# Pool queue during the edge-message gather loop: a small instruction after each indirect gather, with a scratch word in the `bn` area

A Trainium2 kernel in raw Bass, reviewed for correctness before it was run.

## The reference

~~~python
import numpy as np
import jax
import jax.numpy as jnp
def _softmax(x, axis=-1):
    return jax.nn.softmax(x, axis=axis)
def _gelu(x):
    return jax.nn.gelu(x, approximate=True)
def _silu(x):
    return jax.nn.silu(x)
def _sigmoid(x):
    return jax.nn.sigmoid(x)
def _layernorm(x, axis=-1, eps=1e-05):
    m = jnp.mean(x, axis=axis, keepdims=True)
    v = jnp.var(x, axis=axis, keepdims=True)
    return (x - m) / jnp.sqrt(v + eps)
def _scatter_add(tgt, idx, src, axis=0):
    return tgt.at[idx].add(src)
def _segment_sum(src, seg, n):
    return jax.ops.segment_sum(src, seg, n)
kernel_name = 'mk_gps_d1_gnn_r32_a1e355'
def setup_inputs(seed: int=0):
    np.random.seed(seed)
    _w = jnp.asarray
    def _rec_inputs():
        import jax
        import jax.numpy as jnp
        _gk = jax.random.key(seed)
        x = -0.0002117 + 1 * jax.random.normal(jax.random.fold_in(_gk, 1), (3125, 256), jnp.float32)
        src = jax.random.randint(jax.random.fold_in(_gk, 2), (50000,), 0, 3125, jnp.int32)
        dst = jax.random.randint(jax.random.fold_in(_gk, 3), (50000,), 0, 3125, jnp.int32)
        _o = jnp.argsort(dst, stable=True)
        src = src[_o]
        dst = dst[_o]
        edge_weight = jax.random.uniform(jax.random.fold_in(_gk, 12), (50000,), jnp.float32, 0.0, 1)
        return (x, src, dst, edge_weight)
    x, src, dst, edge_weight = _rec_inputs()
    def _L0_gnn_setup():
        import jax, jax.numpy as jnp
        import numpy as np
        N = 3125
        E = 100000
        F_IN = 256
        F_OUT = 256
        key = jax.random.key(seed)
        k1, k2, k3, k4, k5 = jax.random.split(key, 5)
        x = jax.random.normal(k1, (N, F_IN), dtype=jnp.float32)
        edge_row = jax.random.randint(k2, (E,), 0, N, dtype=jnp.int32)
        edge_col = jax.random.randint(k3, (E,), 0, N, dtype=jnp.int32)
        edge_val = jax.random.uniform(k4, (E,), dtype=jnp.float32)
        W = jax.random.normal(k5, (2 * F_IN, F_OUT), dtype=jnp.float32) * (1.0 / np.sqrt(2 * F_IN))
        b = jnp.zeros((F_OUT,), dtype=jnp.float32)
        return {'x': x, 'edge_row': edge_row, 'edge_col': edge_col, 'edge_val': edge_val, 'W': W, 'b': b}
    _L0_gnn_all = _L0_gnn_setup()
    _L0_gnn_in = {k: v for k, v in _L0_gnn_all.items() if k in ('W', 'b')}
    del _L0_gnn_all
    def _L0_mix_setup():
        import jax, jax.numpy as jnp
        import numpy as np
        C_CURV = 1.0
        MIN_NORM = 1e-15
        BALL_EPS = 1e-05
        ATT_EPS = 1e-15
        DIM = 32
        def _norm(x):
            return jnp.clip(jnp.linalg.norm(x, axis=-1, keepdims=True), MIN_NORM)
        def proj(x, c):
            maxnorm = (1.0 - BALL_EPS) / jnp.sqrt(c)
            n = _norm(x)
            return jnp.where(n > maxnorm, x / n * maxnorm, x)
        def expmap0(u, c):
            sc = jnp.sqrt(c)
            n = _norm(u)
            return jnp.tanh(sc * n) * u / (sc * n)
        def logmap0(p, c):
            sc = jnp.sqrt(c)
            n = _norm(p)
            return jnp.arctanh(jnp.clip(sc * n, -1.0 + 1e-07, 1.0 - 1e-07)) * p / (sc * n)
        def mobius_add(x, y, c):
            x2 = jnp.sum(x * x, -1, keepdims=True)
            y2 = jnp.sum(y * y, -1, keepdims=True)
            xy = jnp.sum(x * y, -1, keepdims=True)
            num = (1 + 2 * c * xy + c * y2) * x + (1 - c * x2) * y
            den = 1 + 2 * c * xy + c * c * x2 * y2
            return num / jnp.clip(den, MIN_NORM)
        def conv1d(x, w, pad, groups=1):
            return jax.lax.conv_general_dilated(x, w, (1,), [(pad, pad)], dimension_numbers=('NCH', 'OIH', 'NCH'), feature_group_count=groups)
        def batchnorm(x, gamma, beta):
            mean = jnp.mean(x, axis=(0, 2), keepdims=True)
            var = jnp.var(x, axis=(0, 2), keepdims=True)
            xn = (x - mean) * jax.lax.rsqrt(var + 1e-05)
            return gamma[None, :, None] * xn + beta[None, :, None]
        def _reference_tuple_inner(x, w_qkv, bn_gamma, bn_beta, w_dw, w_pw, w_res, b_res):
            c = C_CURV
            h = logmap0(proj(x, c), c)
            h = jnp.transpose(h, (1, 2, 0))
            h = conv1d(h, w_qkv, pad=2)
            h = batchnorm(h, bn_gamma, bn_beta)
            h = jax.nn.relu(jnp.transpose(h, (2, 0, 1)))
            qkv = proj(expmap0(h, c), c)
            t = jnp.transpose(logmap0(proj(qkv, c), c), (1, 2, 0))
            s = conv1d(t, w_dw, pad=2, groups=t.shape[1])
            s = conv1d(s, w_pw, pad=0, groups=t.shape[1] // DIM)
            cat = jnp.concatenate([t, s], axis=1)
            ai = proj(expmap0(jnp.transpose(cat, (2, 0, 1)), c), c)
            t2 = logmap0(proj(ai, c), c)
            L, N, C2 = t2.shape
            g = C2 // (3 * DIM)
            qkv3 = jnp.transpose(t2, (1, 2, 0)).reshape(N, g, 3 * DIM, L)
            q, k, v = jnp.split(qkv3, 3, axis=2)
            q = jax.nn.relu(q)
            k = jax.nn.relu(k)
            vk = jnp.einsum('ngdl,ngel->ngde', v, k)
            out = jnp.einsum('ngde,ngdl->ngdl', vk, q)
            out = out / (jnp.sum(v, -1, keepdims=True) + ATT_EPS)
            out = jnp.transpose(out.reshape(N, g * DIM, L), (2, 0, 1))
            fx_h = proj(expmap0(out, c), c)
            ft = jnp.transpose(logmap0(proj(fx_h, c), c), (1, 2, 0))
            ft = conv1d(ft, w_res, pad=0) + b_res[None, :, None]
            fx = proj(expmap0(jnp.transpose(ft, (2, 0, 1)), c), c)
            residual = mobius_add(fx, x, c)
            return (fx, residual)
        key = jax.random.key(seed)
        ks = jax.random.split(key, 6)
        L, N, C, TD = (64, 16, 256, 256)
        x = jax.random.normal(ks[0], (L, N, C), jnp.float32) * 0.05
        w_qkv = jax.random.normal(ks[1], (3 * TD, C, 5), jnp.float32) / np.sqrt(C * 5)
        bn_gamma = jnp.ones((3 * TD,), jnp.float32)
        bn_beta = jnp.zeros((3 * TD,), jnp.float32)
        w_dw = jax.random.normal(ks[2], (3 * TD, 1, 5), jnp.float32) / np.sqrt(5.0)
        w_pw = jax.random.normal(ks[3], (3 * TD, DIM, 1), jnp.float32) / np.sqrt(DIM)
        w_res = jax.random.normal(ks[4], (C, 2 * TD, 1), jnp.float32) / np.sqrt(2 * TD)
        b_res = jnp.zeros((C,), jnp.float32)
        return {'x': x, 'w_qkv': w_qkv, 'bn_gamma': bn_gamma, 'bn_beta': bn_beta, 'w_dw': w_dw, 'w_pw': w_pw, 'w_res': w_res, 'b_res': b_res}
    _L0_mix_all = _L0_mix_setup()
    _L0_mix_in = {k: v for k, v in _L0_mix_all.items() if k in ('w_qkv', 'bn_gamma', 'bn_beta', 'w_dw', 'w_pw', 'w_res', 'b_res')}
    del _L0_mix_all
    def _L0_ffn_setup():
        import jax, jax.numpy as jnp
        import numpy as np
        TOP_K = 2
        LN_EPS = 1e-05
        key = jax.random.key(seed)
        ks = jax.random.split(key, 8)
        B, S, D, E, H = (16, 1024, 256, 8, 1024)
        x = jax.random.normal(ks[0], (B, S, D), dtype=jnp.float32)
        Wr = jax.random.normal(ks[1], (D, E), dtype=jnp.float32) * 0.1
        br = jnp.zeros((E,), dtype=jnp.float32)
        ln_g = jnp.ones((E, D), dtype=jnp.float32)
        ln_b = jnp.zeros((E, D), dtype=jnp.float32)
        W1 = jax.random.normal(ks[2], (E, D, H), dtype=jnp.float32) * (1.0 / np.sqrt(D))
        b1 = jnp.zeros((E, H), dtype=jnp.float32)
        W2 = jax.random.normal(ks[3], (E, H, D), dtype=jnp.float32) * (1.0 / np.sqrt(H))
        b2 = jnp.zeros((E, D), dtype=jnp.float32)
        return {'x': x, 'Wr': Wr, 'br': br, 'ln_g': ln_g, 'ln_b': ln_b, 'W1': W1, 'b1': b1, 'W2': W2, 'b2': b2}
    _L0_ffn_all = _L0_ffn_setup()
    _L0_ffn_in = {k: v for k, v in _L0_ffn_all.items() if k in ('Wr', 'br', 'ln_g', 'ln_b', 'W1', 'b1', 'W2', 'b2')}
    del _L0_ffn_all
    return {'x': x, 'src': src, 'dst': dst, 'edge_weight': edge_weight, 'L0_gnn_W': _L0_gnn_in['W'], 'L0_gnn_b': _L0_gnn_in['b'], 'L0_mix_w_qkv': _L0_mix_in['w_qkv'], 'L0_mix_bn_gamma': _L0_mix_in['bn_gamma'], 'L0_mix_bn_beta': _L0_mix_in['bn_beta'], 'L0_mix_w_dw': _L0_mix_in['w_dw'], 'L0_mix_w_pw': _L0_mix_in['w_pw'], 'L0_mix_w_res': _L0_mix_in['w_res'], 'L0_mix_b_res': _L0_mix_in['b_res'], 'L0_ffn_Wr': _L0_ffn_in['Wr'], 'L0_ffn_br': _L0_ffn_in['br'], 'L0_ffn_ln_g': _L0_ffn_in['ln_g'], 'L0_ffn_ln_b': _L0_ffn_in['ln_b'], 'L0_ffn_W1': _L0_ffn_in['W1'], 'L0_ffn_b1': _L0_ffn_in['b1'], 'L0_ffn_W2': _L0_ffn_in['W2'], 'L0_ffn_b2': _L0_ffn_in['b2']}
def reference(x, src, dst, edge_weight, L0_gnn_W, L0_gnn_b, L0_mix_w_qkv, L0_mix_bn_gamma, L0_mix_bn_beta, L0_mix_w_dw, L0_mix_w_pw, L0_mix_w_res, L0_mix_b_res, L0_ffn_Wr, L0_ffn_br, L0_ffn_ln_g, L0_ffn_ln_b, L0_ffn_W1, L0_ffn_b1, L0_ffn_W2, L0_ffn_b2):
    import jax
    import jax.numpy as jnp
    def _L0_gnn_ref(x, edge_row, edge_col, edge_val, W, b):
        import jax, jax.numpy as jnp
        import numpy as np
        N = 3125
        E = 100000
        F_IN = 256
        F_OUT = 256
        gathered = edge_val[:, None] * x[edge_col]
        support = jax.ops.segment_sum(gathered, edge_row, num_segments=N)
        h = jnp.concatenate([x, support], axis=1)
        out = h @ W + b
        return jax.nn.relu(out)
    def _L0_mix_ref(x, w_qkv, bn_gamma, bn_beta, w_dw, w_pw, w_res, b_res):
        import jax, jax.numpy as jnp
        import numpy as np
        C_CURV = 1.0
        MIN_NORM = 1e-15
        BALL_EPS = 1e-05
        ATT_EPS = 1e-15
        DIM = 32
        def _norm(x):
            return jnp.clip(jnp.linalg.norm(x, axis=-1, keepdims=True), MIN_NORM)
        def proj(x, c):
            maxnorm = (1.0 - BALL_EPS) / jnp.sqrt(c)
            n = _norm(x)
            return jnp.where(n > maxnorm, x / n * maxnorm, x)
        def expmap0(u, c):
            sc = jnp.sqrt(c)
            n = _norm(u)
            return jnp.tanh(sc * n) * u / (sc * n)
        def logmap0(p, c):
            sc = jnp.sqrt(c)
            n = _norm(p)
            return jnp.arctanh(jnp.clip(sc * n, -1.0 + 1e-07, 1.0 - 1e-07)) * p / (sc * n)
        def mobius_add(x, y, c):
            x2 = jnp.sum(x * x, -1, keepdims=True)
            y2 = jnp.sum(y * y, -1, keepdims=True)
            xy = jnp.sum(x * y, -1, keepdims=True)
            num = (1 + 2 * c * xy + c * y2) * x + (1 - c * x2) * y
            den = 1 + 2 * c * xy + c * c * x2 * y2
            return num / jnp.clip(den, MIN_NORM)
        def conv1d(x, w, pad, groups=1):
            return jax.lax.conv_general_dilated(x, w, (1,), [(pad, pad)], dimension_numbers=('NCH', 'OIH', 'NCH'), feature_group_count=groups)
        def batchnorm(x, gamma, beta):
            mean = jnp.mean(x, axis=(0, 2), keepdims=True)
            var = jnp.var(x, axis=(0, 2), keepdims=True)
            xn = (x - mean) * jax.lax.rsqrt(var + 1e-05)
            return gamma[None, :, None] * xn + beta[None, :, None]
        def _reference_tuple_inner(x, w_qkv, bn_gamma, bn_beta, w_dw, w_pw, w_res, b_res):
            c = C_CURV
            h = logmap0(proj(x, c), c)
            h = jnp.transpose(h, (1, 2, 0))
            h = conv1d(h, w_qkv, pad=2)
            h = batchnorm(h, bn_gamma, bn_beta)
            h = jax.nn.relu(jnp.transpose(h, (2, 0, 1)))
            qkv = proj(expmap0(h, c), c)
            t = jnp.transpose(logmap0(proj(qkv, c), c), (1, 2, 0))
            s = conv1d(t, w_dw, pad=2, groups=t.shape[1])
            s = conv1d(s, w_pw, pad=0, groups=t.shape[1] // DIM)
            cat = jnp.concatenate([t, s], axis=1)
            ai = proj(expmap0(jnp.transpose(cat, (2, 0, 1)), c), c)
            t2 = logmap0(proj(ai, c), c)
            L, N, C2 = t2.shape
            g = C2 // (3 * DIM)
            qkv3 = jnp.transpose(t2, (1, 2, 0)).reshape(N, g, 3 * DIM, L)
            q, k, v = jnp.split(qkv3, 3, axis=2)
            q = jax.nn.relu(q)
            k = jax.nn.relu(k)
            vk = jnp.einsum('ngdl,ngel->ngde', v, k)
            out = jnp.einsum('ngde,ngdl->ngdl', vk, q)
            out = out / (jnp.sum(v, -1, keepdims=True) + ATT_EPS)
            out = jnp.transpose(out.reshape(N, g * DIM, L), (2, 0, 1))
            fx_h = proj(expmap0(out, c), c)
            ft = jnp.transpose(logmap0(proj(fx_h, c), c), (1, 2, 0))
            ft = conv1d(ft, w_res, pad=0) + b_res[None, :, None]
            fx = proj(expmap0(jnp.transpose(ft, (2, 0, 1)), c), c)
            residual = mobius_add(fx, x, c)
            return (fx, residual)
        return _reference_tuple_inner(x, w_qkv, bn_gamma, bn_beta, w_dw, w_pw, w_res, b_res)[0]
    def _L0_ffn_ref(x, Wr, br, ln_g, ln_b, W1, b1, W2, b2):
        import jax, jax.numpy as jnp
        import numpy as np
        TOP_K = 2
        LN_EPS = 1e-05
        B, S, D = x.shape
        N = B * S
        xt = x.reshape(N, D)
        logits = xt @ Wr + br
        probs = jax.nn.softmax(logits, axis=-1)
        top_p, top_idx = jax.lax.top_k(probs, TOP_K)
        weights = top_p / top_p.sum(axis=-1, keepdims=True)
        mu = xt.mean(axis=-1, keepdims=True)
        var = ((xt - mu) ** 2).mean(axis=-1, keepdims=True)
        xn = (xt - mu) * jax.lax.rsqrt(var + LN_EPS)
        xe = xn[None, :, :] * ln_g[:, None, :] + ln_b[:, None, :]
        h = jax.nn.gelu(jnp.einsum('end,edh->enh', xe, W1) + b1[:, None, :], approximate=False)
        y = jnp.einsum('enh,ehd->end', h, W2) + b2[:, None, :]
        y_tok = jnp.transpose(y, (1, 0, 2))
        sel = jnp.take_along_axis(y_tok, top_idx[:, :, None], axis=1)
        out = (weights[:, :, None] * sel).sum(axis=1)
        return out.reshape(B, S, D)
    xn = _layernorm(x, axis=-1)
    x = x + _L0_gnn_ref(xn, src, dst, edge_weight, L0_gnn_W, L0_gnn_b) + _L0_mix_ref(xn[None], L0_mix_w_qkv, L0_mix_bn_gamma, L0_mix_bn_beta, L0_mix_w_dw, L0_mix_w_pw, L0_mix_w_res, L0_mix_b_res)[0]
    x = x + _L0_ffn_ref(_layernorm(x, axis=-1)[None], L0_ffn_Wr, L0_ffn_br, L0_ffn_ln_g, L0_ffn_ln_b, L0_ffn_W1, L0_ffn_b1, L0_ffn_W2, L0_ffn_b2)[0]
    return x
_drawn_inputs = setup_inputs
def setup_inputs(seed=0):
    import zlib
    import numpy as np
    out = dict(_drawn_inputs(seed))
    spreads = {'L0_gnn_b': (0.0, 0.1),
     'L0_mix_bn_gamma': (1.0, 0.6),
     'L0_mix_bn_beta': (0.0, 1.265),
     'L0_mix_b_res': (0.0, 0.292),
     'L0_ffn_br': (0.0, 0.1),
     'L0_ffn_ln_g': (1.0, 0.2),
     'L0_ffn_ln_b': (0.0, 0.1),
     'L0_ffn_b1': (0.0, 0.1),
     'L0_ffn_b2': (0.0, 0.1)}
    factors = {'L0_mix_w_dw': 4.081, 'L0_mix_w_pw': 3.925}
    for name, (base, spread) in spreads.items():
        noise = np.random.default_rng([zlib.crc32(name.encode()), seed]).standard_normal(out[name].shape)
        drawn = base * np.exp(spread * noise) if base else spread * noise
        out[name] = jnp.asarray(drawn.astype(out[name].dtype))
    for name, factor in factors.items():
        out[name] = (out[name] * factor).astype(out[name].dtype)
    return out
~~~

## The kernel before

This version passed the check below.

Parts that the change does not touch are left out, as marked.

~~~python
from contextlib import ExitStack
import numpy as np
import concourse.bass as bass
from concourse import mybir
ALU = mybir.AluOpType
ACT = mybir.ActivationFunctionType
AX = mybir.AxisListType.X
F32 = mybir.dt.float32
BF16 = mybir.dt.bfloat16
F16 = mybir.dt.float16
I32 = mybir.dt.int32
I16 = mybir.dt.int16
ds = bass.ds
N, C, E = 3125, 256, 50000
T = 125
NT = N // T
EC = E // T
KC = 20
NK = EC // KC
GE = 32
NQ = GE
NF = 4
CODE = 0x1000
ROW = 0xFFF
TOP = 0x3000
LOW = 0x3FFF
EG = 8
BG = 128 // GE
KG = (KC * T + 2 * NT * (GE - 1)) // GE
assert NK * KC == EC and KG <= 128
GM = (EC * T + NT * (GE - 1)) // GE
EB = -(-GM // BG)
SB = -(-GM // EG)
EU = SB + NT - 1
EN = 2 * EU
UP = 228
RS = 8
RL = 3
BQ = 100
assert SB <= 2 * BQ and EU <= UP and UP % 12 == 0
SPARE = 2 * BQ * EG
MID = float(KG * GE // 2)
Q3 = 768
OC = Q3 // 128
NG = 16
TC = 500
NE, H = 8, 1024
TB = (2 * N + NE * 127) // 128
ZG = NE + 2
ZW = C + ZG
LA = [0, 3, 6, 9, 12, 13]
LN_ = 3
WIDE = 6
ROUND = 12582912.0
CEIL = 127.0 / 128 - 0.5 + 1.0 / 256
FLOOR = -0.5 + 1.0 / 256
SR = 8
YB = 5
AHEAD = 10
EARLY = 3
G0 = OC * 7
G1 = G0 + 9
GT = 16
GH = 6
SEG = NT + 3
# ... lines 66 to 69 left out
LN_EPS = 1e-5
MAXNORM = float(np.float32(1.0 - 1e-5))
REACH = float(np.arctanh(np.float64(MAXNORM)))
MIN_NORM = 1e-15
ATT_EPS = 1e-15
GR = 2 * RS
# ... lines 76 to 95 left out
def build(nc, io):
    with ExitStack() as ctx:
        def sb(name, shape, dt=F32):
            return ctx.enter_context(nc.sbuf_tensor(name, shape, dt))
        def sem(name):
            return ctx.enter_context(nc.semaphore(name))
        A = sb("arena_a", [128, OC * N])
        CC = sb("arena_c", [128, NT * C + 2 * N + GR * C])
        D = sb("arena_d", [128, 4 * H])
        ED = sb("arena_e", [128, 4 * H])
        X = sb("x", [128, NT, C])
# ... lines 107 to 119 left out
        HC = A[:, :].rearrange("p (j n) -> p j n", j=OC)
        W1 = A[:, 0:NE * 2 * H].rearrange("p (e k h) -> p e k h", e=NE, k=2)
        b2s = A[:, NE * 2 * H:NE * 2 * H + NE * C].rearrange("p (e c) -> p e c", e=NE)
        ACC = CC[0:T, 2 * N:2 * N + NT * C].rearrange("p (t c) -> p t c", t=NT)
        S = CC[:, 0:2 * N]
        HT = S.rearrange("p (k n) -> p k n", k=2)
        R = CC[:, NT * C + 2 * N:]
# ... lines 127 to 149 left out
        tile_c = cut(EC // 2, BF16)[0:T, :]
        pc = cut(EC)[0:T, :]
        e_q = cut(EC // 2, BF16)[0:T, :]
        member = A[0:T, NT * EC:NT * EC + NT * EC // 2].bitcast(BF16).rearrange("p (t c k) -> p t c k", t=NT, c=KC)
        cut = cutter(A)
        hotq = [cut(NQ * KC // 2, BF16)[0:T, :].rearrange("p (a q c) -> p a q c", q=NQ, c=2) for _ in range(2)]
        hotf = [cut(NF * NQ * KC // 2, BF16)[0:T, :].rearrange("p (a n c) -> p a n c", n=NF * NQ, c=2) for _ in range(2)]
        cut = cutter(A[:, 15000:])
        src_i, dst_i = [cut(EC, I32)[0:T, :] for _ in range(2)]
        w_e, src_f, tile_f, e1 = [cut(EC)[0:T, :] for _ in range(4)]
        w_bits = w_e.bitcast(I32)
        zero = S[:, 3750:3750 + SPARE // BQ * GE * NF // 2]
        cut = cutter(A[:, 15000:])
        hotp = [cut(64 * KC, BF16)[0:T, :].rearrange("p (a n c) -> p a n c", n=128, c=4) for _ in range(2)]
        hb = [cut(C)[0:T, :] for _ in range(2)]
        ybuf = [cut(C)[0:T, :] for _ in range(2)] + [R[0:T, 2700 + C * s:2700 + C * s + C] for s in range(YB - 2)]
        cut = cutter(ED)
        field = cut(NF * EC // 2, BF16)[0:T, :].rearrange("p (f c) -> p f c", f=NF)
        iota_c = cut(128 * 4 // 2, BF16)[0:T, :].rearrange("p (n c) -> p n c", c=4)
        staged = cut(NK * GE * NF // 2)
        ebase = staged[0:T, 0:NT * NK // 2].bitcast(F16)
        stage = staged.bitcast(BF16).rearrange("p (k n) -> p k n", k=NK)
        didx = cut(NK, I32)
        keep_on = cut((NK - 1) * NT // 2 + 1, BF16)[:, 0:(NK - 1) * NT].rearrange("p (k t) -> p k t", t=NT)
        carry = [cut(GE * NF // 2, BF16)[0:NT, :] for _ in range(2)]
        gfirst_t = cut(NK)[0:NT, :]
        cut = cutter(ED[:, 3700:])
        trow, srow, nrow = [cut(n, I32) for n in (UP // 4, UP // 3, UP // 3)]
        cut = cutter(A[:, 11500:])
        iota_u, ubase, usb = [cut(UP) for _ in range(3)]
        ustep, ufrac, uneed = [cut(UP // 2, BF16)[0:NT, :] for _ in range(3)]
        usel = cut(UP, BF16).rearrange("p (q u) -> p q u", q=2)
        udiag = cut(3 * NT)[0:NT, :].rearrange("p (k t) -> p k t", k=3)
        ucol = cut(3)[0:NT, :]
        utile, uneed_f, upack = [cut(UP)[0:1, :] for _ in range(3)]
        place_hot = A[0:NT, 10000:10000 + NK * 64].bitcast(BF16).rearrange("p (k n) -> p k n", k=NK)
        cut = cutter(ED)
        recs_raw = cut(4 * 128 * NF // 2, BF16)[0:BQ, :].rearrange("p (q e f) -> p q e f", q=2, f=NF)
        wcols = cut(2 * UP)
        gix = cut(4 * BQ, I32)
        rowb = cut(UP, BF16)
        cut = cutter(ED)
        code = [cut(2 * UP, I32) for _ in range(2)]
        code += [a[:, 0:2 * UP].bitcast(I32) for a in (ED[:, 2108:2656], ED[:, 2656:3656])]
        cut = cutter(ED)
        hot = [cut(T * 4, BF16).rearrange("p (n c) -> p n c", c=8) for _ in range(2)]
        cut = cutter(ED[:, 2656:])
        sel = [cut(T) for _ in range(SR)]
        cut = cutter(R)
        cut(2 * EC)
        gcmp = cut(NK * NT).rearrange("p (k t) -> p k t", k=NK)
        in_tile, in_chunk = [cut(NT * NK) for _ in range(2)]
        assert 2 * EC + 3 * NK * NT <= 2700
        cut = cutter(R[:, GR * C - 256:])
        ident_b, tri_b, ones_b = [cut(64, BF16) for _ in range(3)]
        ident_h = cut(64, F16)
        cut = cutter(R)
        pa, pb = [cut(EC)[0:T, :] for _ in range(2)]
        cut = cutter(R)
        bits = [cut(EC, I32)[0:T, :] for _ in range(3)] + [w_bits]
        codes = [field[:, f, :].bitcast(I16) for f in range(NF)]
        e_p = bn[0:T, 40:40 + EC // 2].bitcast(BF16)
        cut = cutter(D)
        ng, gcum, gcum2, gfirst, koff, delta = [cut(NT * NK) for _ in range(6)]
        tot_b = cut(NT * NK // 2, BF16)[0:T, :]
        dest, over_, spare, keep = [cut(NK) for _ in range(4)]
        dumped = cut(NK)
        nblk, bcum = [cut(NT) for _ in range(2)]
        u3 = cut(3 * NT).rearrange("p (k t) -> p k t", k=3)
        ucum = cut(NT)
        cut = cutter(D)
        wq = cut(2 * Q3).rearrange("p (k c) -> p k c", k=2)
        bd = cut(OC * 128).rearrange("p (j c) -> p j c", j=OC)
        wres = cut(4 * C).rearrange("p (k c) -> p k c", k=4)
        bres = cut(C)[0:T, :]
        iota_g = D[:, 4096 - T * 4:4096].bitcast(BF16).rearrange("p (n c) -> p n c", c=8)
        cut = cutter(D)
        oT = [cut(500).rearrange("p (k n) -> p k n", k=4) for _ in range(2)]
        osq = cut(512)[0:T, :]
        cut = cutter(bn)
        dw, gamma, beta, bna, bnb, bnt = [cut(OC) for _ in range(6)]
        bst = cut(42 * OC).rearrange("p (j i k) -> p j i k", j=OC, i=7)
        bmv = cut(2 * OC).rearrange("p (j k) -> p j k", j=OC)
        cut = cutter(S)
        ab = [cut(2 * Q3)[0:T, :] for _ in range(2)]
        den = [cut(512)[0:T, :] for _ in range(2)]
        rden, vr = [cut(512)[0:T, :] for _ in range(2)]
        o = [cut(512)[0:T, :] for _ in range(2)]
        ksum = cut(NG)[0:T, :]
        cut = cutter(D)
        zT = [cut(2 * T).rearrange("p (k n) -> p k n", k=2) for _ in range(2)]
        cut = cutter(D)
        lists = [cut(LN_ * 256, BF16)[0:T, :].rearrange("p (a n c) -> p a n c", a=LN_, c=4) for _ in range(2)]
        owner = [cut(LN_ * 6 * TB, BF16)[0:T, :].rearrange("p (a f b c) -> p a f b c", a=LN_, f=3, c=4) for _ in range(2)]
        iota_4 = cut(256, BF16)[0:T, :].rearrange("p (n c) -> p n c", c=4)
        slot_p, slot_q, tile_b = [cut(2 * LA[-1], BF16)[0:T, :] for _ in range(3)]
        late = cut(64, BF16)[0:T, 0:T]
        emin = cut(NE)[0:T, :]
        cut = cutter(D)
        gel = [cut(H) for _ in range(2)]
        W1b = [a.rearrange("p (k h) -> p k h", k=2) for a in (D[:, 2 * H:4 * H], ED[:, 0:2 * H])]
        xsb = [ED[:, 2880 + ZW * s:2880 + ZW * s + ZW] for s in range(4)]
        cut = cutter(node)
        xeT = [cut(2 * 128).rearrange("p (k n) -> p k n", k=2) for _ in range(2)]
        ysb = [cut(C) for _ in range(2)]
        cut = cutter(ED)
        lg, oh1, oh2, cand, t1, t2 = [cut(200)[0:T, :].rearrange("p (t e) -> p t e", t=NT) for _ in range(6)]
        cs, pos, logit0 = [cut(200)[0:T, :] for _ in range(3)]
        m1, m2, i1, i2, e21, den1 = [cut(NT)[0:T, :] for _ in range(6)]
        sl = cut(2 * NT)[0:T, :].rearrange("p (t c) -> p t c", t=NT)
        bexp, bend, adj8 = [cut(NE)[0:T, :] for _ in range(3)]
        bcmp = cut(TB * NE)[0:1, :].rearrange("p (b e) -> p b e", b=TB)
        brow = cut(TB)[0:1, :]
        slot_b = sl.rearrange("p t c -> p (t c)")
        slot_f = cut(2 * NT)[0:T, :]
        wrap = cut(200)[0:T, :]
        msum_b = cut(100, BF16)[0:T, :]
        assert NE * 2 * H + NE * C <= OC * N
        cut = cutter(bn)
        fetch, home = [cut(TB, I32) for _ in range(2)]
        lcol, ocol = [cut(TB) for _ in range(2)]
        gates = sb("gates", [128, ZG * NT])[0:T, :].rearrange("p (t e) -> p t e", t=NT)
        rz, zbias = gates[:, :, NE], gates[:, :, NE + 1]
        wcol = cut(4)
        pone, ppad = [cut(1) for _ in range(2)]
        expert_row = CC[:, NE * 8 * C:NE * 8 * C + TB].bitcast(I32)
        ps = ctx.enter_context(nc.psum_tensor("ps", [128, 8, 512], F32))
        psf = ps[:, :, :].rearrange("p b n -> p (b n)")
        def unit_sums(u):
            return ps[0:T, 6 + u % 2, 0:C]
        ld_src, ld_edges, ld_w, ld_bd = sem("ld_src"), sem("ld_edges"), sem("ld_w"), sem("ld_bd")
        ld_x = [sem(f"ld_x{u}") for u in range(5)]
        ld_g = sem("ld_g")
        zeroed, bd_zeroed = sem("zeroed"), sem("bd_zeroed")
        filled = sem("filled")
        pool_c = sem("pool_c")
        dve_step, pool_step = sem("dve_step"), sem("pool_step")
        row_in = sem("row_in")
        row_out = sem("row_out")
        act_go = sem("act_go")
        mix_added, m_gb = sem("mixing_added"), sem("m_gb")
        mixed = sem("mixed")
        ft_ready, f2_ready = sem("ft_ready"), sem("f2_ready")
        e_tile, e_mem, e_pairs, e_field = sem("edge_tiles"), sem("edge_members"), sem("edge_pairs"), sem("edge_fields")
        e_part, e_read, e_place = sem("edge_partial_groups"), sem("edge_places_read"), sem("edge_first_places")
        e_left, e_carry = sem("edge_groups_left"), sem("edge_groups_carried")
        e_offs = sem("edge_offsets")
        e_bits = sem("edge_weight_bits")
        e_cnt, e_totb, e_pre = sem("edge_counts"), sem("edge_counts_copied"), sem("edge_prefixes")
        e_groups, e_small = sem("edge_groups"), sem("edge_tile_totals")
        e_prod, e_slot = sem("edge_products"), sem("edge_slots_summed")
        e_dest, e_hot, e_mm, e_stage = sem("edge_dest"), sem("edge_hot"), sem("edge_sort_mm"), sem("edge_staged")
        e_scat, e_tr, e_rec = sem("edge_scattered"), sem("edge_transposed"), sem("edge_records")
        u_steps, u_mm, u_rows = sem("unit_steps"), sem("unit_mm"), sem("unit_rows")
        landed, freed = sem("superblocks_landed"), sem("superblocks_free")
        ln_ready, hb_ready = sem("ln_ready"), sem("hb_ready")
        tp_done, tp_evac = sem("tp_done"), sem("tp_evac")
        y_mm, y_ready, acc_ready, acc_init = sem("y_mm"), sem("y_ready"), sem("acc_ready"), sem("acc_init")
        y_out = [sem(f"y_stored{k}") for k in range(YB)]
        qk_mm, qk_act, qk_dve = sem("qk_mm"), sem("qk_act"), sem("qk_dve")
        bn_ready, hc_ready, bd_ready = sem("bn_ready"), sem("hc_ready"), sem("bd_ready")
        p_h, p_s, a_h, a_s, a_root = sem("mix_h"), sem("mix_s"), sem("mix_h_out"), sem("mix_s_out"), sem("mix_root")
        v_eps, a_den, v_at = sem("mix_eps"), sem("mix_den"), sem("mix_attention")
        p_tr, a_oT, a_sq, p_ft, a_out = sem("mix_tr"), sem("mix_oT"), sem("mix_sq"), sem("mix_ft"), sem("mix_out")
        recs_in = sem("recs_in")
        gix_ready = sem("gix_ready")
        gth = [sem(f"gathered{k}") for k in range(GR)]
        hot_ready, selm, g_mm, g_acc = sem("selection_hot"), sem("selection_ready"), sem("g_mm"), sem("g_acc")
        n_x, n_v, n_p = sem("node_rows"), sem("node_stats"), sem("node_rows_of_pool")
        z_tr, z_T, z_lg = sem("z_tr"), sem("z_T"), sem("z_lg")
        routed, prefixed = sem("routed"), sem("prefixed")
        tok_slots = sem("token_slots_ready")
        z_out, g_ready, g_out = sem("z_stored"), sem("gates_ready"), sem("gates_stored")
        base_out = sem("out_base_stored")
        l_hot, l_own, l_tile, l_mm, l_idx = sem("list_hot"), sem("list_owner"), sem("list_tile"), sem("list_mm"), sem("list_indices")
        w1_in, w2_in, b_in = sem("w1_in"), sem("w2_in"), sem("b_in")
        xs_in = [sem(f"xs_in{k}") for k in range(4)]
        m_xt, m_xe, m_g1, m_ge, m_g2, m_y = [sem("m_" + n) for n in ("xt", "xe", "g1", "ge", "g2", "y")]
        m_w1, dve_go = sem("m_w1"), sem("dve_go")
        gate_w = sem("gate_weights_ready")
        m_bias = sem("m_bias_added")
        m_wc, m_xn = sem("m_wc"), sem("m_rows_normalised")
        added = sem("expert_added")
        block = ctx.enter_context(nc.Block())
        @block.sync
        def _(sp):
            sp.wait_ge(ld_src, 16)
            x_t = io["x"].rearrange("(t p) c -> p t c", p=T)
            for u in range(5):
                sp.dma_start(X[0:112, 5 * u:5 * u + 5, :], x_t[0:112, 5 * u:5 * u + 5, :]).then_inc(ld_x[u], 16)
                sp.dma_start(X[112:T, 5 * u:5 * u + 5, :], x_t[112:T, 5 * u:5 * u + 5, :]).then_inc(ld_x[u], 16)
            for half in range(2):
                sp.dma_start(gnn2[:, :, C * half:C * half + C],
                             io["gnn_W"][C * half:C * half + C, :].rearrange("(k p) c -> p k c", k=2)).then_inc(ld_g, 16)
            sp.dma_start(bg[0:T, :], io["gnn_b"].partition_broadcast(T)).then_inc(ld_g, 16)
            sp.wait_ge(zeroed, 1 + SPARE // BQ // BG)
            sp.dma_start(io["rec_d"][0:SPARE, :].rearrange("(p j) f -> p (j f)", p=BQ), zero[0:BQ, :].bitcast(BF16)).then_inc(filled, 16)
            sp.dma_start(Wr, io["Wr"].rearrange("(k p) e -> p k e", p=128)).then_inc(ld_w, 16)
            sp.dma_start(br[0:T, :], io["br"].partition_broadcast(T)).then_inc(ld_w, 16)
            sp.dma_start(b1T, io["b1T"]).then_inc(ld_w, 16)
            sp.dma_start(lng, io["ln_gT"].rearrange("(k p) e -> p k e", p=128)).then_inc(ld_w, 16)
            sp.dma_start(lnb, io["ln_bT"].rearrange("(k p) e -> p k e", p=128)).then_inc(ld_w, 16)
            y_t = io["y_d"].rearrange("(t p) c -> p t c", p=T)
            for t in range(NT):
                sp.wait_ge(y_ready, t + 1)
                sp.dma_start(y_t[:, t, :], ybuf[t % YB]).then_inc(y_out[t % YB], 16)
                if t == AHEAD + 4:
                    sp.wait_ge(u_steps, 1)
                    sp.wait_ge(e_dest, 1)
                    sp.dma_start(wq, io["w_qT"].rearrange("(k p) c -> p k c", p=128)).then_inc(ld_w, 16)
                    sp.dma_start(dw, io["w_dw"]).then_inc(ld_w, 16)
                    sp.dma_start(gamma, io["bn_gamma"]).then_inc(ld_w, 16)
                    sp.dma_start(beta, io["bn_beta"]).then_inc(ld_w, 16)
                    sp.dma_start(wres, io["w_resT"].rearrange("(k p) c -> p k c", p=128)).then_inc(ld_w, 16)
                    sp.dma_start(bres, io["b_res"].partition_broadcast(T)).then_inc(ld_w, 16)
            sp.wait_ge(e_scat, 16 * NK)
            sp.dma_start(recs_raw.rearrange("p q e f -> p q (e f)")[:, 0, :],
                         io["rec_d"][0:SPARE, :].rearrange("(q p g) n -> p q (g n)", q=2, p=BQ)[:, 0, :]).then_inc(recs_in, 16)
            sp.wait_ge(bd_zeroed, 1)
            for a in range(4):
                sp.dma_start(bd[32 * a:32 * a + 32, :, 32 * a:32 * a + 32],
                             io["w_pwT"].rearrange("k (j a c) -> k j a c", j=OC, a=4)[:, :, a, :]).then_inc(ld_bd, 16)
            def load_w2(e):
                sp.dma_start(W2[:, e, :, :], io["W2"][e]).then_inc(w2_in, 16)
            sp.wait_ge(u_rows, 1)
            left = {}
            for s in range(SB):
                d = s - (RS - RL)
                if d >= 0:
                    if d % 3 == 0:
                        packed = sp.value_load(nrow[0:1, d // 3:d // 3 + 1], min_val=0, max_val=2 ** 24 - 1)
                        for i in range(3):
                            left[d + i] = (packed >> 8 * i) & 255
                    sp.wait_ge(g_mm, sp.compute_val(left.pop(d) + 1))
                    sp.sem_inc(freed, 1)
                for b in range(2 * s, min(2 * s + 2, EB)):
                    sp.wait_ge(gth[b % GR], 16 * (b // GR + 1))
                sp.sem_inc(landed, 1)
            sp.wait_ge(mixed, 1)
            sp.wait_ge(g_mm, EU)
            for e in range(NE):
                sp.dma_start(W1[:, e, :, :], io["W1"][e]).then_inc(w1_in, 16)
            z_t = io["z_d"].rearrange("(t p) c -> p t c", p=T)
            for u in range(5):
                t = 5 * u
                sp.wait_ge(n_x, t + 5 - third(t + 4))
                sp.wait_ge(n_p, third(t + 4))
                sp.dma_start(z_t[0:112, t:t + 5, 0:C], X[0:112, t:t + 5, :]).then_inc(z_out, 16)
                sp.dma_start(z_t[112:T, t:t + 5, 0:C], X[112:T, t:t + 5, :]).then_inc(z_out, 16)
            for e in (7, 3, 4):
                load_w2(e)
            sp.wait_ge(g_ready, 1)
            sp.dma_start(z_t[0:112, :, C:ZW], gates[0:112, :, :]).then_inc(g_out, 16)
            sp.dma_start(z_t[112:T, :, C:ZW], gates[112:T, :, :]).then_inc(g_out, 16)
            sp.wait_ge(xs_in[0], 16)
            sp.wait_ge(xs_in[1], 16)
            for e in (5, 6):
                load_w2(e)
            sp.dma_start(b2s, io["b2"].partition_broadcast(128)).then_inc(b_in, 16)
            out_t = io["out"][0:N, :].rearrange("(t p) c -> p t c", p=T)
            for u in range(5):
                t = 5 * u
                sp.dma_start(out_t[0:112, t:t + 5, :], X[0:112, t:t + 5, :]).then_inc(base_out, 16)
                sp.dma_start(out_t[112:T, t:t + 5, :], X[112:T, t:t + 5, :]).then_inc(base_out, 16)
        @block.gpsimd
        def _(pool):
            P = nc.gpsimd
            count = [0]
            def chain(ins):
                count[0] += 1
                ins.then_inc(pool_step, 1)
                pool.wait_ge(pool_step, count[0])
            P.iota(iota, [[1, 128]], base=0, channel_multiplier=0, allow_small_or_imprecise_dtypes=True).then_inc(pool_c, 1)
            P.iota(pcol, [[0, 1]], base=0, channel_multiplier=1, allow_small_or_imprecise_dtypes=True).then_inc(pool_c, 1)
            for mask, n in ((in_tile, NK), (in_chunk, NT)):
                m3 = mask.rearrange("p (a b) -> p a b", b=n)
                P.memset(m3[:, :, 0:1], 0.0).then_inc(pool_c, 1)
                P.memset(m3[:, :, 1:n], 1.0).then_inc(pool_c, 1)
            pool.wait_ge(ld_edges, 32)
            pool.wait_ge(e_bits, 1)
            P.tensor_scalar(codes[2], bits[2], float(CODE), None, ALU.add)
            P.tensor_scalar(codes[3], bits[3], float(CODE), None, ALU.add).then_inc(e_field, 1)
            P.iota(pcol2, [[0, 1]], base=BQ, channel_multiplier=1, allow_small_or_imprecise_dtypes=True).then_inc(pool_c, 1)
            P.iota(spare, [[128, NK]], base=SPARE, channel_multiplier=1,
                   allow_small_or_imprecise_dtypes=True).then_inc(pool_c, 1)
            P.iota(iota_c, [[1, 128], [0, 4]], base=0, channel_multiplier=0, allow_small_or_imprecise_dtypes=True).then_inc(pool_c, 1)
            P.iota(iota_g, [[1, T], [0, 8]], base=0, channel_multiplier=0, allow_small_or_imprecise_dtypes=True).then_inc(pool_c, 1)
            P.memset(zero, 0.0).then_inc(zeroed, 1)
            pool.wait_ge(zeroed, 1)
            empty = zero.bitcast(I16).rearrange("p (b g e f) -> p b (g e) f", g=BG, e=GE, f=NF)
            for b in range(SPARE // BQ // BG):
                P.iota(empty[:, b, :, 0], [[1, 128]], base=CODE + 512 * b, channel_multiplier=0, allow_small_or_imprecise_dtypes=True).then_inc(zeroed, 1)
            kt = "p (k t) -> p k t"
            gfirst_k, gcum_k, koff_k, delta_k = [a.rearrange(kt, k=NK) for a in (gfirst, gcum, koff, delta)]
            step_k = gcum2.rearrange("p (t k) -> p k t", t=NT)
            pool.wait_ge(e_groups, 1)
            pool.wait_ge(pool_c, 10)
            places = pcol.to_broadcast([128, NK])
            P.tensor_scalar(gcmp, gfirst_k, pcol, None, ALU.is_le)
            P.tensor_scalar(over_, gcum_k[:, :, NT - 1], pcol, None, ALU.is_le)
            chain(P.tensor_tensor(spare, spare, places, ALU.subtract))
            pool.wait_ge(e_part, 1)
            chain(P.tensor_tensor(over_[:, 0:NK - 1], over_[:, 0:NK - 1], dumped[:, 0:NK - 1], ALU.add))
            P.tensor_scalar(keep, over_, -1.0, 1.0, ALU.mult, ALU.add)
            chain(P.tensor_tensor(spare, spare, over_, ALU.mult))
            P.tensor_tensor(spare, spare, places, ALU.add)
            pool.wait_ge(e_small, 1)
            chain(P.tensor_tensor(delta_k, nblk.unsqueeze(1).to_broadcast([128, NK, NT]), step_k, ALU.subtract))
            P.tensor_copy(koff_k[:, :, 0:1], delta_k[:, :, 0:1])
            chain(P.tensor_tensor(koff_k[:, :, 1:NT], delta_k[:, :, 1:NT], delta_k[:, :, 0:NT - 1], ALU.subtract))
            chain(P.tensor_tensor(gcmp, gcmp, koff_k, ALU.mult))
            pool.sem_inc(e_offs, 1)
            P.iota(iota_u, [[1, UP]], base=0, channel_multiplier=0, allow_small_or_imprecise_dtypes=True).then_inc(pool_c, 1)
            for k in range(1, NK):
                P.tensor_scalar(place_hot[:, k, :], iota[0:NT, :], gfirst_t[:, k:k + 1], None, ALU.is_equal).then_inc(e_place, 1)
            pool.wait_ge(e_dest, 1)
            pool.wait_ge(filled, 16)
            for k in range(NK):
                pool.wait_ge(e_stage, k + 1)
                pool.indirect_dma_start(io["rec_d"], bass.IndirectOffsetOnAxis(didx[:, k:k + 1], 0), stage[:, k, :], None).then_inc(e_scat, 16)
            pool.wait_ge(u_steps, 1)
            P.memset(bd, 0.0).then_inc(bd_zeroed, 1)
            for k in range(YB):
                pool.wait_ge(y_out[k], 16 * len(range(k, NT, YB)))
            pool.wait_ge(gix_ready, 1)
            for b in range(EB):
                if b % 2 == 0:
                    need(pool, freed, b // 2 - RS + 1)
                if b == GR - 1:
                    pool.wait_ge(e_tr, 2)
                at = (2 * (b // 2 // BQ) + b % 2) * BQ + b // 2 % BQ
                pool.indirect_dma_start(ring[:, b % GR, :], None, io["y_d"],
                                        bass.IndirectOffsetOnAxis(gix[:, at:at + 1], 0)).then_inc(gth[b % GR], 16)
            pool.wait_ge(g_acc, EU)
            pool.wait_ge(mixed, 1)
            for t in range(2, NT, 3):
                chain(P.tensor_scalar(ACC[:, t, :], ACC[:, t, :], 0.0, None, ALU.max))
                P.tensor_tensor(X[0:T, t, :], ACC[:, t, :], X[0:T, t, :], ALU.add).then_inc(n_p, 1)
            lift = [T, NT, NE]
            pool.wait_ge(gate_w, 1)
            P.tensor_tensor(lg, oh1, wgt1.unsqueeze(2).to_broadcast(lift), ALU.mult)
            chain(P.tensor_tensor(cand, oh2, wgt2.unsqueeze(2).to_broadcast(lift), ALU.mult))
            P.tensor_tensor(gates[:, :, 0:NE], lg, cand, ALU.add).then_inc(g_ready, 1)
            pool.wait_ge(l_idx, 1)
            pool.wait_ge(z_out, 32 * (NT // 5))
            pool.wait_ge(g_out, 32)
            def fetch_tokens(b):
                need(pool, m_xt, b - 3)
                need(pool, m_wc, b - 3)
                pool.indirect_dma_start(xsb[b % 4], None, io["z_d"],
                                        bass.IndirectOffsetOnAxis(fetch[:, b:b + 1], 0)).then_inc(xs_in[b % 4], 16)
            for b in range(3):
                fetch_tokens(b)
            for b in range(TB):
                if b + 3 < TB:
                    fetch_tokens(b + 3)
                pool.wait_ge(m_bias, b + 1)
                if b == 0:
                    pool.wait_ge(base_out, 32 * (NT // 5))
                need(pool, added, 16 * b)
                pool.indirect_dma_start(io["out"], bass.IndirectOffsetOnAxis(home[:, b:b + 1], 0), ysb[b % 2], None,
                                        compute_op=ALU.add, oob_is_err=True).then_inc(added, 16)
            pool.wait_ge(added, 16 * TB)
        @block.tensor
        def _(pe):
            pe.wait_ge(e_mem, 1)
            for c in range(KC):
                mm = nc.tensor.matmul(ps[0:T, 0, 0:NT * NK], ident_b[0:T, 0:T], member[:, :, c, :], start=(c == 0), stop=(c == KC - 1))
            mm.then_inc(e_cnt, 1)
            pe.wait_ge(e_pairs, 1)
            for d in range(1, KC):
                lo = NK * d if d > 1 else 0
                nc.tensor.matmul(ps[0:T, 3, lo:EC], ident_b[0:T, 0:T], same[:, d - 1, lo:EC], start=(d == 1), stop=False)
            pe.wait_ge(e_totb, 1)
            nc.tensor.matmul(ps[0:T, 1, 0:NT * NK], tri_b[0:T, 0:T], tot_b, start=True, stop=True)
            nc.tensor.matmul(ps[:, 2, 0:NT * NK], ones_b[0:T, :], tot_b, start=True, stop=True).then_inc(e_pre, 1)
            pe.wait_ge(ld_g, 48)
            def turn(t):
                pe.wait_ge(hb_ready, t + 1)
                need(pe, tp_evac, t - 1)
                for k in range(2):
                    mm = nc.tensor.transpose(ps[:, 4 - 2 * (t % 2), 128 * k:128 * k + T],
                                             hb[t % 2][:, 128 * k:128 * k + 128], ident[0:T, 0:T])
                mm.then_inc(tp_done, 1)
            def nodes(t):
                pe.wait_ge(tp_evac, t + 1)
                need(pe, y_ready, t - 2)
                need(pe, acc_ready, t - 2)
                for k in range(2):
                    mm = nc.tensor.matmul(ps[0:T, 5 + t % 3, :], HT[:, k, T * t:T * t + T], gnn2[:, k, :], start=(k == 0), stop=(k == 1))
                mm.then_inc(y_mm, 1)
            def tile(t):
                if t + 1 < NT:
                    turn(t + 1)
                nodes(t)
            turn(0)
            for t in range(EARLY):
                tile(t)
            for u in range(5):
                pe.wait_ge(e_prod, u + 1)
                for t in range(5 * u, 5 * u + 5):
                    mm = nc.tensor.matmul(ps[0:T, 3, 0:EC], ident_h[0:T, 0:T], prod[:, t, :, :].rearrange("p c k -> p (c k)"),
                                          start=False, stop=(t == NT - 1))
            mm.then_inc(e_slot, 1)
            for t in range(EARLY, AHEAD):
                tile(t)
            for k in range(NK):
                pe.wait_ge(e_hot, k + 1)
                need(pe, e_stage, k - 1)
                for c in range(KC):
                    mm = nc.tensor.matmul(ps[:, k % 2, 0:NF * NQ], hotp[k % 2][:, c // 4, :, c % 4], hotf[k % 2][:, c // 2, :, c % 2],
                                          start=(c == 0), stop=(k == 0 and c == KC - 1))
                    if k >= 1 and c == KC // 2:
                        if k == 1:
                            pe.wait_ge(e_part, 1)
                            pe.wait_ge(e_read, 1)
                        pe.wait_ge(e_stage, k)
                        nc.tensor.matmul(ps[0:NT, 3, 0:NF * NQ], keep_on[:, k - 1, :], stage[:, k - 1, :], start=True, stop=True).then_inc(e_left, 1)
                if k >= 1:
                    pe.wait_ge(e_place, k)
                    pe.wait_ge(e_carry, k)
                    mm = nc.tensor.matmul(ps[:, k % 2, 0:NF * NQ], place_hot[:, k, :],
                                          carry[(k - 1) % 2], start=False, stop=True)
                mm.then_inc(e_mm, 1)
                for t in range(tiles_to(k), tiles_to(k + 1)):
                    tile(t)
            pe.wait_ge(u_steps, 1)
            pe.wait_ge(e_carry, NK - 1)
            pe.wait_ge(tp_evac, NT)
            nc.tensor.matmul(ps[:, 3, 0:UP], ones_b[0:NT, :], ustep, start=True, stop=True)
            nc.tensor.matmul(ps[:, 3, UP:2 * UP], ones_b[0:NT, :], ufrac, start=True, stop=True)
            nc.tensor.matmul(ps[:, 4, 0:UP], ones_b[0:NT, :], uneed, start=True, stop=True).then_inc(u_mm, 1)
            pe.wait_ge(e_stage, NK)
            pe.wait_ge(recs_in, 32)
            psb = psf[:, 0:256].bitcast(BF16)
            for q in range(2):
                for j in range(2):
                    at = 128 * (2 * q + j)
                    mm = nc.tensor.transpose(psb[:, at:at + BQ], recs_raw[:, q, 128 * j:128 * j + 128, 0], ident_b[0:BQ, 0:BQ])
            mm.then_inc(e_tr, 1)
            pe.wait_ge(u_rows, 1)
            pe.wait_ge(y_ready, NT)
            pe.wait_ge(acc_ready, NT)
            for f in range(NF):
                for j in range(2):
                    for q in range(2):
                        mm = nc.tensor.matmul(ps[:, (1, 2, 5, 6)[f], UP * j:UP * j + UP], recs_raw[:, q, 128 * j:128 * j + 128, f],
                                              usel[0:BQ, q, :], start=(q == 0), stop=(q == 1))
            mm.then_inc(e_tr, 1)
            pe.wait_ge(e_rec, 3)
            blocks = {}
            def sum_edges(u):
                if u % 3 == 0:
                    packed = pe.value_load(srow[0:1, u // 3:u // 3 + 1], min_val=0, max_val=2 ** 24 - 1)
                    for i in range(3):
                        blocks[u + i] = pe.compute_val((packed >> 8 * i) & 255)
                s = blocks.pop(u)
                at = nc.s_assert_within(pe.compute_val((s & (RS - 1)) * 2), 0, GR - 2,
                                        skip_runtime_bounds_check_because="three bits, doubled")
# ... lines 609 to 752 left out
        def _(act):
# ... lines 754 to 820 left out
            AH = 6
# ... lines 822 to 941 left out
        def _(v):
            V = nc.vector
# ... lines 944 to 1125 left out
            HB = NT // 2
# ... lines 1127 to 1456 left out
INPUTS = ["x", "src", "dst", "edge_weight", "gnn_W", "gnn_b", "w_qT", "bn_gamma", "bn_beta", "w_dw", "w_pwT",
          "w_resT", "b_res", "Wr", "br", "ln_gT", "ln_bT", "W1", "b1T", "W2", "b2"]
def kernel(x, src, dst, edge_weight, L0_gnn_W, L0_gnn_b, L0_mix_w_qkv, L0_mix_bn_gamma, L0_mix_bn_beta,
# ... lines 1460 to 1472 left out
    for name, value in zip(INPUTS, values):
        a = np.ascontiguousarray(value)
        arrays["in_" + name] = a
        io[name] = nc.dram_tensor("in_" + name, a.shape, mybir.dt.from_np(a.dtype), kind="ExternalInput").ap()
    io["out"] = nc.dram_tensor("out", (N + 128, C), F32, kind="ExternalOutput").ap()
    io["y_d"] = nc.dram_tensor("y_d", (N, C), F32, kind="Internal").ap()
    io["rec_d"] = nc.dram_tensor("rec_d", (SPARE + NK * 128, GE * NF), BF16, kind="Internal").ap()
    io["z_d"] = nc.dram_tensor("z_d", (N, ZW), F32, kind="Internal").ap()
# ... lines 1481 to 1483 left out
~~~

## The change

The Pool engine issues 397 indirect gathers that bring rows of `y_d` into the ring for the edge sums. The change reserves one scratch word, `pause`, in the `bn` scratch area and has Pool clear it after each gather. The small engine instruction spaces out the descriptor generation on the Pool queue while the rest of the kernel runs. Nothing reads the word, so the results are meant to stay as they were.

~~~diff
--- before.py
+++ after.py
@@ -271,8 +271,9 @@
         gates = sb("gates", [128, ZG * NT])[0:T, :].rearrange("p (t e) -> p t e", t=NT)
         rz, zbias = gates[:, :, NE], gates[:, :, NE + 1]
         wcol = cut(4)
         pone, ppad = [cut(1) for _ in range(2)]
+        pause = cut(1)[0:1, :]
         expert_row = CC[:, NE * 8 * C:NE * 8 * C + TB].bitcast(I32)
         ps = ctx.enter_context(nc.psum_tensor("ps", [128, 8, 512], F32))
         psf = ps[:, :, :].rearrange("p b n -> p (b n)")
         def unit_sums(u):
@@ -479,8 +480,9 @@
                     pool.wait_ge(e_tr, 2)
                 at = (2 * (b // 2 // BQ) + b % 2) * BQ + b // 2 % BQ
                 pool.indirect_dma_start(ring[:, b % GR, :], None, io["y_d"],
                                         bass.IndirectOffsetOnAxis(gix[:, at:at + 1], 0)).then_inc(gth[b % GR], 16)
+                P.memset(pause, 0.0)
             pool.wait_ge(g_acc, EU)
             pool.wait_ge(mixed, 1)
             for t in range(2, NT, 3):
                 chain(P.tensor_scalar(ACC[:, t, :], ACC[:, t, :], 0.0, None, ALU.max))
~~~

## The check

The check is the build for the chip, then a run in the instruction-level simulator with its race detector on. The run must end, and the outputs must be finite and agree with the reference within bounds. The ways it can end:

A. it passes
B. a data race: two accesses to the same memory (SBUF, PSUM or DRAM) that nothing orders, a PSUM bank conflict among them
C. a semaphore race: a wait that different increments can meet, or an increment or clear that is not ordered with a wait and can change what the wait sees
D. deadlock or hang: instructions wait on each other for ever, whether the build finds the cycle, the simulator stops, or the run times out
E. NaN or inf turns up in an output or on the way
F. wrong values: finite, but they differ from the reference by more than the check allows
G. a read of memory that was never written or still holds another tile's data, or an access out of bounds
H. the build refuses the kernel: no space, an operand or instruction that the hardware rules do not allow, or a check of the builder such as low-precision accumulation
I. the chip stops the program with an error

## The review, before the run

**Where `pause` lies.** The cutter in force is the `cutter(bn)` opened for `fetch, home`; `gates = sb(...)` does not change it.
- TB = (6250 + 1016)//128 = 56.
- `fetch`, `home`, `lcol`, `ocol` take words 0–223, `wcol` 224–227, `pone` 228 and `ppad` 229.
- `pause` is therefore word 230 of partition 0.

**What else uses that word.** `bn` is overlaid by phase.
- `e_p = bn[0:T, 40:40 + EC // 2]` covers words 40–239. It belongs to the edge sort, which is over before `gix_ready`.
- `dw, gamma, beta, bna, bnb, bnt` take 6·6 = 36 words. `bst = cut(42 * OC)` covers 36–287 and `bmv` 288–299.
- Word 230 is offset 194 in `bst`: j = 4, i = 4, k = 2. It is a batch-norm statistic of qkv channel 512, from the fifth chunk of 500 tokens.

The neighbours in the new word's cutter are node-phase names, used after mixing. `pause` is written much earlier, in the gather loop, so the overlay's phase rule does not cover it.

**When `bst` is live.** The DVE body is not shown, but the visible code bounds it.
- The qkv output is `HC`, laid over arena A. That arena holds `hotq`, `hotf`, `place_hot` and `usel` until the sort and the record matmuls end. The projection must follow them, near `pe.wait_ge(e_rec, 3)`, where `sum_edges` is also set up.
- The gather loop starts at `gix_ready` and makes EB = 397 trips, throttled by `need(pool, freed, b // 2 - RS + 1)`. `freed` follows `g_mm`, so the loop lasts nearly as long as all EU = 223 unit sums.
- Pool waits for `mixed` only after the loop. `G0 = OC * 7` = 42 equals the count of qkv chunks, which suggests that sums are interleaved with the projection.

**What orders the two.** The memset carries no `then_inc`, and Pool waits on no batch-norm semaphore in the loop. `e_tr` and `gix_ready` say nothing about `bst`.
- Suppose the chain DVE → PE → `g_mm` → SP → `freed` → Pool orders late memsets after a statistics write. The ring still lets Pool run 16 blocks ahead, and the first 16 trips do not depend on `freed`.
- In the other direction, `gth` reports the DMA's completion. No semaphore reports the memset's, so DVE cannot know that it has landed.

Pool's write is therefore unordered with DVE's write of `bst[0, 4, 4, 2]` and with the read that aggregates it. This is a plain SBUF race between two engines. If it went unseen, channel 512 could lose one term of its statistics, a finite error.

**Checked and found safe.**
- Space: `bn` already holds at least 300 words, so word 230 fits.
- Operand: a one-partition, one-word fp32 SBUF memset on Pool is legal, and word alignment holds.
- Semaphores: no increment or wait is added, so `gth`, `freed` and `pool_step` counts are unchanged.
- Deadlock: the memset waits on nothing and only delays Pool.
- `fetch`, `home`, `wcol`, `pone` and `ppad` keep their offsets because `pause` is cut last.
- The gathers' destinations, `gix` columns and `y_out` waits are untouched.
- Successive memsets write the same value to one word on one engine and nothing reads `pause`. They add only a same-engine write after write.

**Least trusted place:** `pause = cut(1)[0:1, :]` on the `bn` cutter, together with `P.memset(pause, 0.0)` inside a loop that overlaps the batch-norm statistics.

Chances: A 5%, B 86%, C 1%, D 1%, E 1%, F 4%, G 1%, H 1%, I 0%.

Forecast: B

## The result

The version failed with a data race.

~~~text
RaceCondition: Single-core race (core 0)
WRITE(bn) without proper synchronization with prior op WRITE(bn) which is Pool instruction #76, but this WRITE is only synchronized with Pool instructions through #53.
Prior Instruction I-2950 :  PL Memset out=[dt.float32@bn_set+230:[[300, 1], [1, 1]]] mode=Const constant=0 
Current Instruction I-2954 :  PL Memset out=[dt.float32@bn_set+230:[[300, 1], [1, 1]]] mode=Const constant=0 
~~~

## The repair

A later version passed the same check. Against the failing version:

~~~diff
--- before.py
+++ after.py
@@ -266,19 +266,18 @@
         msum_b = cut(100, BF16)[0:T, :]
         assert NE * 2 * H + NE * C <= OC * N
         cut = cutter(bn)
         fetch, home = [cut(TB, I32) for _ in range(2)]
         lcol, ocol = [cut(TB) for _ in range(2)]
         gates = sb("gates", [128, ZG * NT])[0:T, :].rearrange("p (t e) -> p t e", t=NT)
         rz, zbias = gates[:, :, NE], gates[:, :, NE + 1]
         wcol = cut(4)
         pone, ppad = [cut(1) for _ in range(2)]
-        pause = cut(1)[0:1, :]
         expert_row = CC[:, NE * 8 * C:NE * 8 * C + TB].bitcast(I32)
         ps = ctx.enter_context(nc.psum_tensor("ps", [128, 8, 512], F32))
         psf = ps[:, :, :].rearrange("p b n -> p (b n)")
         def unit_sums(u):
             return ps[0:T, 6 + u % 2, 0:C]
         ld_src, ld_edges, ld_w, ld_bd = sem("ld_src"), sem("ld_edges"), sem("ld_w"), sem("ld_bd")
         ld_x = [sem(f"ld_x{u}") for u in range(5)]
         ld_g = sem("ld_g")
         zeroed, bd_zeroed = sem("zeroed"), sem("bd_zeroed")
@@ -472,22 +471,23 @@
             P.memset(bd, 0.0).then_inc(bd_zeroed, 1)
             for k in range(YB):
                 pool.wait_ge(y_out[k], 16 * len(range(k, NT, YB)))
             pool.wait_ge(gix_ready, 1)
             for b in range(EB):
                 if b % 2 == 0:
                     need(pool, freed, b // 2 - RS + 1)
                 if b == GR - 1:
                     pool.wait_ge(e_tr, 2)
+                if b >= 3:
+                    pool.wait_ge(gth[(b - 3) % GR], 16 * ((b - 3) // GR + 1))
                 at = (2 * (b // 2 // BQ) + b % 2) * BQ + b // 2 % BQ
                 pool.indirect_dma_start(ring[:, b % GR, :], None, io["y_d"],
                                         bass.IndirectOffsetOnAxis(gix[:, at:at + 1], 0)).then_inc(gth[b % GR], 16)
-                P.memset(pause, 0.0)
             pool.wait_ge(g_acc, EU)
             pool.wait_ge(mixed, 1)
             for t in range(2, NT, 3):
                 chain(P.tensor_scalar(ACC[:, t, :], ACC[:, t, :], 0.0, None, ALU.max))
                 P.tensor_tensor(X[0:T, t, :], ACC[:, t, :], X[0:T, t, :], ALU.add).then_inc(n_p, 1)
             lift = [T, NT, NE]
             pool.wait_ge(gate_w, 1)
             P.tensor_tensor(lg, oh1, wgt1.unsqueeze(2).to_broadcast(lift), ALU.mult)
             chain(P.tensor_tensor(cand, oh2, wgt2.unsqueeze(2).to_broadcast(lift), ALU.mult))
~~~

## Which parts matter

Each of these was run through the same check:

- only the part of the repair at lines 481 to 481 (from `at = (2 * (b // 2 // BQ) + b % 2) * BQ + b // 2 % BQ`) of the failing version: failed with a data race, as before
- only the part of the repair at lines 484 to 484 (from `P.memset(pause, 0.0)`) of the failing version: passed the check

## Why

**The fault.** Two lines make it together:

- `pause = cut(1)[0:1, :]`, one word of `bn` shared by every trip;
- `P.memset(pause, 0.0)`, run after each gather with no `then_inc` and no wait for the previous one.

EB = 397, so Pool issues 397 writes to the same word. The offset follows from the cutter: 4·56 words for `fetch`, `home`, `lcol` and `ocol`, 4 for `wcol` and 2 for `pone` and `ppad`, so `pause` is word 230. The message prints `bn_set+230` on both sides, in a row of 300 words.

**How the message comes about.** Both instructions are Pool memsets of that word, I-2950 and then I-2954. The prior one is Pool instruction #76. When the current one runs, the waits Pool has passed prove completion of Pool instructions only through #53. The detector does not take program order on Pool as proof that #76 has finished, so the two writes are unordered.

No semaphore in the loop supplied the proof:

- The memset increments nothing, so it does not announce its own completion.
- `gth` counts gathers landing.
- `freed` is raised by SP from `g_mm`.
- `e_tr` comes from the Tensor engine.

Elsewhere in the same function, dependent Pool work is ordered explicitly. `chain` increments `pool_step` and waits for it. `P.memset(zero, 0.0).then_inc(zeroed, 1)` is followed by `pool.wait_ge(zeroed, 1)` before Pool writes into that memory again.

**Which part of the repair counts.** Taking out `P.memset(pause, 0.0)` alone passed the check. With no memset there is no repeated writer, and nothing reads `pause`, so no result was meant to depend on it. This cures the fault: the conflicting accesses are gone rather than hidden.

Adding only `pool.wait_ge(gth[(b - 3) % GR], 16 * ((b - 3) // GR + 1))` failed with a data race, as before. The order of the code explains it. The memset before trip b's is that of trip b−1. The wait speaks of gather b−3, which precedes memset b−3 in Pool's code, and it reports a DMA's completion, not a memset's. What the wait does is hold Pool until gather b−3 has landed before it issues gather b. That paces the gathers by another means and has nothing to do with the race.

Removing the `pause` allocation was not needed: that line lies outside the part that passed. An unused word in `bn` is harmless.

**What stays open.**

- Word 230 also belongs to `bst`, the batch-norm statistics. Whether a memset is unordered with DVE's accesses there was not reported; the printed race names Pool on both sides. Removing the memset closes that question too.
- Wrapping the memset in `chain` should order the memsets with one another, but it would leave the `bst` overlap as it is (not run).
- The message does not name the trips, but #76 comes 23 Pool instructions after #53, which fits 20 scatters, the `bd` memset, the first gather and its memset: the pair is that of trips 0 and 1.

## On a chip

The reported pair looks harmless on a chip: both writes put the same zero in a word that nothing reads as `pause`, and both fall to the one Q7 core that owns partition 0, which the Trainium skill's GPSIMD Engine Reference says starts its next instruction after finishing its share of the last. A zero landing in `bst` while the statistics are live could give finite wrong values, but that rests only on the overlapping offsets in the code, and no run shows the timing.

## The review in hindsight

The letter was right and both guilty lines were named, but the pair the tool reported is one the review had cleared. It listed as safe: "Successive memsets write the same value to one word on one engine and nothing reads `pause`. They add only a same-engine write after write." That assumed that program order on Pool counts as order, or that equal values excuse an overlap.

Two places in the same Pool function argued against it. `chain` waits on `pool_step` after an instruction whose result Pool uses next. `pool.wait_ge(zeroed, 1)` stands between Pool's memset of `zero` and Pool's own iotas into it, which is a same-engine write after write guarded by a semaphore. Setting the bare memset beside those lines would have pointed to the race without any knowledge of the Vector engine.

The step that decided the forecast was the overlay of word 230 on `bst` and the missing `then_inc`. The reported pair turns on the missing increment and the missing wait for it; the overlay plays no part in that pair. The `bst` conflict itself remains unconfirmed, and "This is a plain SBUF race between two engines" was stated more firmly than the bounds it rested on.

## What to carry to other kernels

When an instruction that writes a fixed scratch word goes into a loop, check it first against its own previous trip: the run shows the race detector objecting to two identical Pool writes of a word that nothing reads as `pause`. Program order on Pool does not count as order there, so look for the wait that proves the earlier write complete. In the run with only the `gth` wait, a wait on an earlier gather's semaphore did not supply that proof for the memsets.
